# A change to a kernel

A Trainium2 kernel in Tile. Each change is traced through the code before it is run; then its result is given, and at the end why.

## The inputs

From the reference program:

~~~python
kernel_name = 'mk_macaron_d1_jaxref_r8_032874'
_drawn_inputs = setup_inputs
def setup_inputs(seed: int=0):
    np.random.seed(seed)
    _w = jnp.asarray
    def _L0_attn_setup():
        import jax, jax.numpy as jnp
        import numpy as np
        BATCH, SEQ, D_MODEL, N_HEADS, D_HEAD = (2, 256, 256, 16, 128)
        ATTN_SCALE = np.sqrt(D_HEAD).astype(np.float32)
        IGNORE = jnp.float32(-100000.0)
        key = jax.random.key(seed)
        ks = jax.random.split(key, 5)
        init = 1.0 / np.sqrt(D_MODEL)
        return {'x': jax.random.normal(ks[0], (BATCH, SEQ, D_MODEL), jnp.float32), 'W_Q': jax.random.normal(ks[1], (N_HEADS, D_MODEL, D_HEAD), jnp.float32) * init, 'W_K': jax.random.normal(ks[2], (N_HEADS, D_MODEL, D_HEAD), jnp.float32) * init, 'W_V': jax.random.normal(ks[3], (N_HEADS, D_MODEL, D_HEAD), jnp.float32) * init, 'W_O': jax.random.normal(ks[4], (N_HEADS, D_HEAD, D_MODEL), jnp.float32) * init, 'b_Q': jnp.zeros((N_HEADS, D_HEAD), jnp.float32), 'b_K': jnp.zeros((N_HEADS, D_HEAD), jnp.float32), 'b_V': jnp.zeros((N_HEADS, D_HEAD), jnp.float32), 'b_O': jnp.zeros((D_MODEL,), jnp.float32)}
    _L0_attn_in = _L0_attn_setup()
    def _L0_ffn_setup():
        import jax, jax.numpy as jnp
        import numpy as np
        H = 256
        E = 8
        TOP_K = 2
        I_MOE = 176
        I_SH = 704
        BS, NT = (2, 64)
        key = jax.random.key(seed)
        ks = jax.random.split(key, 7)
        s = lambda d: (1.0 / np.sqrt(d)).astype(np.float32)
        return {'hidden_states': jax.random.normal(ks[0], (BS, NT, H), jnp.float32), 'gate_w': jax.random.normal(ks[1], (E, H), jnp.float32) * s(H), 'w1': jax.random.normal(ks[2], (E, 2 * I_MOE, H), jnp.float32) * s(H), 'w2': jax.random.normal(ks[3], (E, H, I_MOE), jnp.float32) * s(I_MOE), 'shared_gate_up_w': jax.random.normal(ks[4], (2 * I_SH, H), jnp.float32) * s(H), 'shared_down_w': jax.random.normal(ks[5], (H, I_SH), jnp.float32) * s(I_SH), 'shared_gate_w': jax.random.normal(ks[6], (1, H), jnp.float32) * s(H)}
    _L0_ffn_in = _L0_ffn_setup()
    _d = {'L0_attn_x': _L0_attn_in['x'], 'L0_attn_W_Q': _L0_attn_in['W_Q'], 'L0_attn_W_K': _L0_attn_in['W_K'], 'L0_attn_W_V': _L0_attn_in['W_V'], 'L0_attn_W_O': _L0_attn_in['W_O'], 'L0_attn_b_Q': _L0_attn_in['b_Q'], 'L0_attn_b_K': _L0_attn_in['b_K'], 'L0_attn_b_V': _L0_attn_in['b_V'], 'L0_attn_b_O': _L0_attn_in['b_O'], 'L0_ffn_gate_w': _L0_ffn_in['gate_w'], 'L0_ffn_w1': _L0_ffn_in['w1'], 'L0_ffn_w2': _L0_ffn_in['w2'], 'L0_ffn_shared_gate_up_w': _L0_ffn_in['shared_gate_up_w'], 'L0_ffn_shared_down_w': _L0_ffn_in['shared_down_w'], 'L0_ffn_shared_gate_w': _L0_ffn_in['shared_gate_w']}
    _x0 = _d['L0_attn_x']
    _d['L0_attn_x'] = jax.random.normal(jax.random.fold_in(jax.random.key(seed), 1), (4, 256, 256), dtype=_x0.dtype)
    del _x0
    return _d
def setup_inputs(seed=0):
    import zlib
    import numpy as np
    out = dict(_drawn_inputs(seed))
    spreads = {'L0_attn_b_Q': (0.0, 0.1),
     'L0_attn_b_K': (0.0, 0.1),
     'L0_attn_b_V': (0.0, 0.1),
     'L0_attn_b_O': (0.0, 0.1)}
    factors = {}
    for name, (base, spread) in spreads.items():
        noise = np.random.default_rng([zlib.crc32(name.encode()), seed]).standard_normal(out[name].shape)
        drawn = base * np.exp(spread * noise) if base else spread * noise
        out[name] = jnp.asarray(drawn.astype(out[name].dtype))
    for name, factor in factors.items():
        out[name] = (out[name] * factor).astype(out[name].dtype)
    return out
~~~

## The kernel

This version passes the check below. Parts that the changes do not touch are left out, as marked.

~~~python
import math
from contextlib import ExitStack
import concourse.bass as bass
import concourse.tile as tile
from concourse import mybir
from concourse.masks import make_identity
from concourse._compat import with_exitstack
F32 = mybir.dt.float32
F32R = mybir.dt.float32r
BF16 = mybir.dt.bfloat16
I32 = mybir.dt.int32
AF = mybir.ActivationFunctionType
ALU = mybir.AluOpType
AX = mybir.AxisListType
P = 128
B, S, D = 4, 256, 256
H, DH = 16, 128
E, IM, ISH = 8, 176, 704
NT = B * S // P
TPB = 4
NB = NT // TPB
TB = TPB * P
DC = D // P
GU = 2 * IM
REST = IM - P
HALF = 64
NSC = ISH // P
# ... lines 28 to 39 stand in the diff
    ctx: ExitStack,
    tc: tile.TileContext,
    x,
    w_route,
    w_gu,
    w_down,
    w_sgu,
    w_sdown,
    w_heads,
# ... lines 49 to 52 left out
):
    nc = tc.nc
    const = ctx.enter_context(tc.tile_pool(name="const", bufs=1))
    work = ctx.enter_context(tc.tile_pool(name="work", bufs=2))
    small = ctx.enter_context(tc.tile_pool(name="small", bufs=1))
    psum = ctx.enter_context(tc.tile_pool(name="psum", bufs=2, space=bass.MemoryType.PSUM))
    dram = ctx.enter_context(tc.tile_pool(name="dram", bufs=1, space=bass.MemoryType.DRAM))
    def ps_a(name):
        return psum.tile([P, 512], F32, tag="a", name=name, bufs=4)
    def ps_b(name):
# ... lines 63 to 70 stand in the diff
        size = math.prod(shape)
        if dtype == BF16:
            size //= 2
        v = area[:, start : start + size]
        if dtype is not None:
            v = v.bitcast(dtype)
        if len(shape) == 2:
            v = v.rearrange("p (a b) -> p a b", b=shape[1])
        elif len(shape) == 3:
            v = v.rearrange("p (a b c) -> p a b c", b=shape[1], c=shape[2])
        return v
    W = DC * GH * DH
    m = {}
    def area(name, phase, size, dtype):
        return work.tile([P, size], dtype, tag=name, name=f"{name}_{phase}", bufs=1)
    def area_a(phase):
        t = area("area_a", phase, E * DC * GU, F32R)
# ... lines 88 to 95 left out
    def area_b(phase):
        t1 = area("area_b1", phase, 6 * TB, F32R)
        t2 = area("area_b2", phase, 5 * TB, F32 if phase == 2 else F32R)
        if phase != 2:
            m["hid"] = [carve((t1, t2)[i // 6], i % 6 * TB, [TB]) for i in range(11)]
            return
        m["wqk1"] = [[carve(t1, (q * 2 + i) * W, [DC, GH * DH]) for i in range(2)] for q in range(2)]
        m["z"].append([carve(t1, 4 * W + i * TB, [TB]) for i in range(2)])
        m["v"] = [carve(t2, 2 * b * TB, [TPB, GH * DH]) for b in range(2)]
        m["aT"] = [carve(t2, 4 * TB, [3 * P])]
    def area_c(phase):
        t1 = area("area_c1", phase, 2688, F32 if phase == 2 else F32R)
        t2 = area("area_c2", phase, 1536, F32)
        if phase == 2:
            m["q"] = [carve(t1, b * TB, [TB]) for b in range(2)]
            m["k"] = [carve(t1, (2 + b) * TB, [TB]) for b in range(2)]
            m["aT"].append(carve(t1, 4 * TB, [3 * P]))
            m["s"] = [carve(t2, b * 3 * P, [3, P]) for b in range(4)]
            return
# ... lines 115 to 122 stand in the diff
        m["at"] = carve(t2, 1024, [2, NT, E])
    xt = [keep(f"x{blk}", [P, TPB, D]) for blk in range(NB)]
    def load_x(blk, t0, t1):
        rows = slice((blk * TPB + t0) * P, (blk * TPB + t1) * P)
        nc.sync.dma_start(xt[blk][:, t0:t1, :], x[rows, :].rearrange("(t p) d -> p t d", p=P))
    cst = keep("cst", [P, sum(CONSTS.values())])
    part, at = {}, 0
    for name, size in CONSTS.items():
        part[name] = cst[:, at : at + size]
        at += size
    ident = part["ident"]
# ... lines 134 to 149 stand in the diff
    def router_weights():
        raw = staged("wr_raw", [P, DC, E + 1], w_route, nc.sync)
        split(raw, wr[0][:, :, : E + 1], wr[1][:, :, : E + 1])
    wsgu = [keep(f"wsgu{i}", [P, 11, DC, P], F32R) for i in range(2)]
    def sgu_weights(c):
        n = slice(c, min(c + 2, 11))
        raw = staged(f"sgu{c}", [P, n.stop - n.start, DC, P], w_sgu[:, n], nc.sync)
        split(raw, wsgu[0][:, n], wsgu[1][:, n])
    wsdown = [keep(f"wsdown{i}", [P, NSC + 1, D], F32R) for i in range(2)]
    def sdown_weights(c):
        n = slice(c, c + 2)
        raw = staged(f"sdown{c}", [P, 2, D], w_sdown[:, n], nc.sync)
        split(raw, wsdown[0][:, n], wsdown[1][:, n])
    one8 = keep("one8", [P, E])
    nc.gpsimd.memset(one8, 1.0)
    ones = keep("ones", [P, P], BF16)
    nc.gpsimd.memset(ones, 1.0)
    hid = [keep(f"hid{i}", [P, 2 * P]) for i in range(2)]
# ... lines 168 to 171 left out
    before = keep("before", [P, P], BF16)
    def gu_weights(n, e, lo_eng):
        raw = staged(f"w1_{n}_{e}", [P, DC * GU], w_gu[:, e, :], nc.sync)
        if n == 1:
            nc.scalar.copy(w1hi[:, e], raw)
        lo_eng.tensor_tensor(m["w1lo"][:, e], raw, w1hi[:, e], ALU.subtract)
    def down_weights(e, lo_eng):
        raw = staged(f"w2_{e}", [P, 2, D], w_down[e], nc.sync)
        split(raw, w2[0][:, e], w2[1][:, e], lo_eng)
    def passes(ps, ws, xs, start, stop):
        for i, (a, b) in enumerate(((0, 0), (0, 1), (1, 0))):
            nc.tensor.matmul(ps, ws[a], xs[b], start=start and i == 0, stop=stop and i == 2)
# ... lines 184 to 186 left out
    def stats(blk, n, tt):
        nm = f"{n}_{blk}"
        if tt == 0:
            mvs[blk] = small.tile([P, TPB, 2], F32, tag="mv", name=f"mv_{nm}", bufs=2)
        st = small.tile([P, 6], F32, tag="st", name=f"st_{nm}_{tt}", bufs=4)
        nc.vector.bn_stats(st, xt[blk][:, tt, :])
        return lambda: nc.vector.bn_aggr(mvs[blk][:, tt, :], st)
    def root(blk, n):
        rss[blk] = rs = small.tile([P, TPB], F32, tag="rs", name=f"rs_{n}_{blk}", bufs=2)
        nc.vector.tensor_scalar(rs, mvs[blk][:, :, 1], LN_EPS, None, ALU.add)
        nc.gpsimd.tensor_tensor(rs, rs, half, ALU.pow)
    def measure(blk, n):
        for f in [stats(blk, n, tt) for tt in range(TPB)]:
            f()
        root(blk, n)
    def norm(blk, n):
        xn[n, blk] = t = work.tile([P, TPB, D], F32, tag="xn", name=f"xn_{n}_{blk}", bufs=1)
        for tt in range(TPB):
            nc.vector.tensor_scalar(
                t[:, tt, :], xt[blk][:, tt, :], mvs[blk][:, tt, 0:1], rss[blk][:, tt : tt + 1],
                ALU.subtract, ALU.mult,
# ... lines 208 to 214 stand in the diff
        for dc in range(DC):
            for tt in range(TPB):
                nc.tensor.transpose(
                    pts[dc][:, tt * P : (tt + 1) * P], xn[n, blk][:, tt, dc * P : (dc + 1) * P], ident
                )
            nc.scalar.copy(xT[blk][0][:, dc, :], pts[dc])
            nc.vector.tensor_tensor(xT[blk][1][:, dc, :], pts[dc], xT[blk][0][:, dc, :], ALU.subtract)
    lg = {}
    lT = {}
    def stat(n, name, shape=(P, NT), dt=F32):
        return small.tile(list(shape), dt, tag=name, name=f"{name}_{n}")
    def logits(blk, n):
        pl = ps_b(f"pl_{n}_{blk}")
# ... lines 228 to 234 stand in the diff
        pt = ps_b(f"plt_{n}_{blk}")
        for tt in range(TPB):
            nc.tensor.transpose(
                pt[:, tt * 16 : tt * 16 + E + 1], lT[blk][: E + 1, tt * P : (tt + 1) * P],
                ident[: E + 1, : E + 1],
            )
        nc.vector.tensor_copy(
            lg[n][:, blk * TPB : (blk + 1) * TPB, :],
            pt[:, : TPB * 16].rearrange("p (t e) -> p t e", e=16)[:, :, : E + 1],
        )
    def route(n):
        lo = lg[n][:, :, :E]
        oh = stat(n, "oh", (P, 2, NT, E))
        gates = stat(n, "gates", (P, 3, NT))
        def spread(t):
            return t.unsqueeze(2).to_broadcast([P, NT, E])
        def first_max(src, k, oh_k):
            m = stat(n, f"m{k}")
            nc.vector.tensor_reduce(m, src, AX.X, ALU.max)
            eq = stat(n, "eq", (P, NT, E))
            nc.vector.tensor_tensor(eq, src, spread(m), ALU.is_equal)
            nc.vector.tensor_mul(eq, eq, rank)
            r = stat(n, "r")
            nc.vector.tensor_reduce(r, eq, AX.X, ALU.max)
# ... lines 259 to 264 stand in the diff
        both = stat(n, "both", (P, NT + 1, E), BF16)
        nc.vector.memset(both[:, NT, :], 0.0)
        nc.vector.tensor_tensor(both[:, :NT, :], oh[:, 0], oh[:, 1], ALU.add)
        nc.vector.tensor_sub(gates[:, 0, :], m1, m2)
        nc.vector.tensor_sub(gates[:, 1, :], m2, m1)
        nc.vector.tensor_copy(gates[:, 2, :], lg[n][:, :, E])
        nc.scalar.activation(gates, gates, AF.Tanh, scale=0.5)
        nc.vector.tensor_scalar(gates, gates, 0.25, 0.25, ALU.mult, ALU.add)
        yield gates, None, None
        pr = ps_b(f"pr_{n}")
        nc.tensor.matmul(
            pr[:, : (NT + 1) * E], before, both.rearrange("p t e -> p (t e)"), start=True, stop=False
        )
        for t in range(NT):
            nc.tensor.matmul(
                pr[:, (t + 1) * E : (NT + 1) * E].rearrange("p (t e) -> p t e", e=E),
                ones,
                both[:, t : t + 1, :].to_broadcast([P, NT - t, E]),
# ... lines 283 to 288 left out
        nc.vector.tensor_tensor(
            more, pr3[:, NT, :].unsqueeze(2).to_broadcast([P, E, NT]), thr, ALU.is_gt
        )
        nt_e = stat(n, "nt_e", (P, E))
        nc.vector.tensor_reduce(nt_e, more, AX.X, ALU.add)
        end = stat(n, "end", (P, E))
        nc.vector.tensor_tensor_scan(end, one8, nt_e, 0.0, ALU.mult, ALU.add)
        first = stat(n, "first", (P, E))
        nc.vector.tensor_sub(first, end, nt_e)
        nc.vector.scalar_tensor_tensor(
            rk, first.unsqueeze(1).to_broadcast([P, NT, E]), float(P), pr3[:, :NT, :],
            ALU.mult, ALU.add,
        )
        atk = m["at"]
        nc.vector.tensor_tensor(
            atk, oh, rk.unsqueeze(1).to_broadcast([P, 2, NT, E]), ALU.mult
        )
# ... lines 306 to 311 stand in the diff
        nc.vector.tensor_scalar(split_i[:, 1], slot_i, P - 1, None, ALU.bitwise_and)
# ... lines 313 to 321 stand in the diff
                place[:, ts].unsqueeze(2).to_broadcast([P, NT, P]),
                part["iota"].unsqueeze(1).to_broadcast([P, NT, P]),
                ALU.is_equal,
            )
        past = m["past"]
        nc.vector.tensor_tensor(
            past, parts[:, 0].unsqueeze(2).to_broadcast([P, 2 * NT, J]),
# ... lines 329 to 341 stand in the diff
            nc.tensor.matmul(
# ... lines 343 to 353 stand in the diff
            part["edge"][0:1].unsqueeze(2).to_broadcast([1, J, E]), ALU.is_le,
        )
        ex = stat(n, "ex", (1, J))
# ... lines 357 to 377 stand in the diff
        nc.scalar.copy(t[0], pt3)
        nc.vector.tensor_tensor(t[1], pt3, t[0], ALU.subtract)
    w1f = w1hi.rearrange("p e i -> p (e i)")
    w2f = [w.rearrange("p e c d -> p (e c d)") for w in w2]
    chosen = {}
    def expert_b(n, j, expert):
        if j % 4 == 0:
            n4 = min(4, SLOT_TILES - j)
            _, vals = nc.values_load_multi_w_load_instructions(
                expert[0:1, j : j + n4], engines=[mybir.EngineType.PE], min_val=0, max_val=E - 1,
                skip_runtime_bounds_check_because="a count of ones, cut at E - 1",
# ... lines 389 to 392 left out
        pg = ps_a(f"pg_{n}_{j}")
        for dc in range(DC):
# ... lines 395 to 403 left out
        nc.vector.tensor_mul(
            h[:, P:].rearrange("p (i r) -> p i r", i=2)[:, :, :REST],
            sl[:, P:].unsqueeze(1).to_broadcast([P, 2, REST]),
            pg[:, IM + P : GU].unsqueeze(1).to_broadcast([P, 2, REST]),
        )
    def expert_c(n, j):
        ph = ps_c(f"ph_{n}_{j}")
        for c in range(2):
            nc.tensor.transpose(
                ph[:, c * P : (c + 1) * P], hid[j % 2][:, c * P : (c + 1) * P], ident
            )
        t = m["hT"][j % 3]
        nc.scalar.copy(t.rearrange("p c t -> p (c t)"), ph[:, : 2 * P])
        nc.vector.tensor_tensor(m["hL"][j % 3], ph[:, :P], t[:, 0, :], ALU.subtract)
        nc.vector.tensor_tensor(t[HALF:, 1, :], ph[HALF:, P : 2 * P], t[HALF:, 1, :], ALU.subtract)
    def expert_d(n, j):
        e = chosen[j]
        py = ps_a(f"py_{n}_{j}")
        at = [bass.ds(e * (2 * D) + c * D, D) for c in range(2)]
        t = m["hT"][j % 3]
# ... lines 424 to 485 stand in the diff
        for i in range(2):
            nc.tensor.matmul(
                po[:, :D], m["hid"][0][:, cols], wsdown[i][:, NSC, :], start=i == 0, stop=False
            )
        for c in range(NSC):
            passes(
                po[:, :D], [t[:, cols] for t in m["hid"][2 * c + 1 : 2 * c + 3]],
                [w[:, c, :] for w in wsdown], False, c == NSC - 1,
            )
        xx = xt[blk][:, tt, :]
        t = blk * TPB + tt
        nc.vector.scalar_tensor_tensor(xx, po[:, :D], gates[:, 2, t : t + 1], xx, ALU.mult, ALU.add)
    bqkv = keep("bqkv", [P, 3, H])
    bq, bk, bv = (bqkv[:, i, :] for i in range(3))
    bo = keep("bo", [P, D])
    def biases():
        nc.sync.dma_start(bqkv, b_qkv)
        nc.sync.dma_start(bo, b_o.partition_broadcast(P))
# ... lines 504 to 512 stand in the diff
        h = g * GH + j
        w = m[f"wqk{g % 2}"]["qk".index(name)]
        pp = ps_a(f"p{name}_{blk}_{h}")
        for dc in range(DC):
            passes(
                pp, [t[:, dc, j * DH : (j + 1) * DH] for t in w], [t[:, dc, :] for t in xT[blk]],
                dc == 0, dc == DC - 1,
            )
        if name == "q":
            nc.scalar.activation(m["q"][i % 2], pp, AF.Identity, bias=bq[:, h : h + 1])
        else:
            nc.vector.tensor_scalar(m["k"][i % 2], pp, bk[:, h : h + 1], None, ALU.add)
    def values(i, b):
        g, blk, _ = units[i]
        pv = ps_a(f"pv_{blk}_{g}_{b}")
        for k in range(2):
            cols = slice((2 * b + k) * P, (2 * b + k + 1) * P)
# ... lines 530 to 538 left out
    def scores(i, b):
        o = b * S
        nm = f"{i}_{b}"
        q, k = m["q"][i % 2], m["k"][i % 2]
        ps = ps_b(f"ps_{nm}")
# ... lines 544 to 567 left out
    def turn_scores(i, b):
        pt = ps_c(f"pt_{i}_{b}")
# ... lines 570 to 577 left out
        g, blk, j = units[i]
# ... lines 579 to 590 left out
    def project_out(i, b):
        g, blk, _ = units[i]
# ... lines 593 to 600 left out
        xx = xt[blk][:, 2 * b : 2 * b + 2, :].rearrange("p t d -> p (t d)")
        nc.vector.tensor_add(xx, po, xx)
    def attention_step(i, extra=()):
        extra = dict(extra)
# ... lines 605 to 624 left out
                values(nxt, b)
        others(0)
        turn_scores(i, 0)
        turn_scores(i, 1)
        do(3)
        others(1)
        do(4)
        weigh(i)
# ... lines 633 to 660 stand in the diff
            "turn": lambda blk: turn(blk, n),
            "logits": lambda blk: logits(blk, n),
            "lturn": lambda blk: logits_turn(blk, n),
            "route": lambda _: routing(),
            "fetch": lambda _: first_fetches(),
            "a": lambda j: expert_a(n, j),
        }
        def planned(plan):
            return {
# ... lines 670 to 692 stand in the diff
        return plan
    def heads(g, *names):
        return [lambda n=n: load_head(g, n) for n in names]
    def splits(g, *names):
        return [lambda n=n: split_head(g, n) for n in names]
    for area_x in (area_a, area_b, area_c):
        area_x(1)
    load_x(0, 0, 2)
    load_x(0, 2, 4)
    measure(0, 1)
# ... lines 703 to 754 stand in the diff
    project(0, "k")
    values(0, 0)
    for tt in range(TPB):
        state1["come"](TPB + tt)
# ... lines 759 to 773 stand in the diff
                1: [(2, splits(g + 1, "k")), (5, heads(g + 1, "v"))],
                2: [(2, splits(g + 1, "v"))],
                3: [],
            }[r])
        if g > 0 and r == 0:
            also(extra, [(4, heads(g, "o"))])
        if g > 0 and r == 1:
            also(extra, [(1, splits(g, "o"))])
        if i == last:
            extra = {
# ... lines 784 to 830 stand in the diff
    from concourse.bass_utils import run_bass_kernel_spmd
    a = {n.removeprefix("L0_"): np.asarray(v) for n, v in inputs.items()}
    w1 = a["ffn_w1"].transpose(2, 0, 1)
    w1 = w1.reshape(DC, P, E, GU).transpose(1, 2, 0, 3)
    sgu = a["ffn_shared_gate_up_w"]
    g, u = sgu[:ISH], sgu[ISH:]
    n = NSC * P
    chunks = np.stack([g[:n].reshape(NSC, P, D), u[:n].reshape(NSC, P, D)], axis=1)
    sgu = np.concatenate([chunks.reshape(2 * n, D), g[n:], u[n:]], axis=0)
    sgu = sgu.reshape(2 * NSC + 1, P, DC, P).transpose(3, 0, 2, 1)
    route = np.concatenate([a["ffn_gate_w"], a["ffn_shared_gate_w"]], axis=0)
    w2 = a["ffn_w2"].transpose(0, 2, 1)
    rest = np.pad(w2[:, P:], ((0, 0), (0, HALF - REST), (0, 0)))
    down = np.stack([w2[:, :P], np.concatenate([rest, rest], axis=1)], axis=2)
    sdown = a["ffn_shared_down_w"].T
    sdown = np.concatenate([sdown, sdown[n:]], axis=0).reshape(NSC + 1, P, D).transpose(1, 0, 2)
    heads = [
# ... lines 848 to 851 left out
    heads = np.stack(heads, axis=1)
    arrays = {
        "x": a["attn_x"].reshape(B * S, D),
        "w_route": route.T.reshape(DC, P, E + 1).transpose(1, 0, 2),
        "w_gu": w1.reshape(P, E, DC * GU),
# ... lines 857 to 859 left out
        "w_heads": heads,
        "b_qkv": np.stack([a[f"attn_b_{n}"].T for n in "QKV"], axis=1),
        "b_o": a["attn_b_O"],
    }
    row = np.arange(P)
    consts = {
        "ident": np.eye(P),
        "before": row[:, None] < row[None, :],
        "iota": np.tile(row, (P, 1)),
        "mask": np.concatenate([NEG * (row[:, None] < row[None, :] - o) for o in (0, P, 0)], axis=1),
# ... lines 870 to 876 stand in the diff
    nc = bacc.Bacc("TRN2", target_bir_lowering=False, num_devices=1)
    args = [
        nc.dram_tensor(n, v.shape, mybir.dt.from_np(v.dtype), kind="ExternalInput").ap()
# ... lines 880 to 886 stand in the diff
~~~

## The check

Each version is built for the chip and then run in the instruction-level simulator with its race detector on. The run must end, and the outputs must be finite and agree with the reference within bounds. A version can fail by a data race, a semaphore race, a deadlock, NaN or inf, wrong values, a read of memory that it has not written, or a refusal by the build. The simulator fills memory that was never written with NaN and refuses most reads of bytes that still belong to an earlier tile. Tile gives a tile its slot at its first write; tiles of one tag take their slots in the order in which the code first writes them, while other ready work may be reordered; a deadlock over slots is found when the kernel is built.

## Change 1, to the kernel above

~~~diff
--- before.py
+++ after.py
@@ -28,12 +28,17 @@
 GH = 2
 NG = H // GH
 SLOT_TILES = 2 * NT + E - 1
+STEPS = 2 * (11 + TPB)
+SPAN = 2 * B * S
+XG = 6
+STAGES = 4
 NEG = -1.0e30
 LN_EPS = 1e-5
 SCALE = 1.0 / math.sqrt(DH)
 CONSTS = {
     "ident": P, "before": P, "iota": P, "mask": 3 * P, "rank": NT * E, "thr": E * NT,
-    "edge": SLOT_TILES, "tok": 2 * NT,
+    "edge": SLOT_TILES, "tok": 1 + 2 * NT,
+    "spare": SLOT_TILES,
 }
 @with_exitstack
 def tile_macaron(
@@ -63,8 +68,8 @@
         return psum.tile([P, 512], F32, tag="b", name=name)
     def ps_c(name):
         return psum.tile([P, 512], F32, tag="c", name=name)
-    normed = dram.tile([B * S, D], F32, name="normed")
-    results = dram.tile([SLOT_TILES * P, D], F32, name="results")
+    normed = dram.tile([B * S + 1, D], F32, name="normed")
+    results = dram.tile([1 + 2 * SPAN + SLOT_TILES * P, D], F32, name="results")
     def keep(name, shape, dtype=F32):
         return const.tile(list(shape), dtype, tag=name, name=name)
     def carve(area, start, shape, dtype=None):
@@ -115,8 +120,8 @@
         m["xgT"] = [[carve(t1, (b * 2 + i) * D, [DC, P]) for i in range(2)] for b in range(3)]
         m["hT"] = [carve(t1, 1536 + b * 384, [2, P]) for b in range(3)]
         m["hL"] = [carve(t1, 1536 + b * 384 + 256, [P]) for b in range(3)]
-        m["xg"] = [carve(t2, b * D, [D]) for b in range(4)]
-        m["y"] = [carve(t2, 1024 + b * D, [D]) for b in range(2)]
+        m["xg"] = [carve(t2, b * D, [D]) for b in range(XG)]
+        m["back"] = [carve(t2, b * 2 * D, [2, D]) for b in range(XG // 2)]
         J = SLOT_TILES
         m["past"] = carve(t2, 0, [2 * NT, J])
         m["here"] = carve(t2, 2 * NT * J, [2, 2 * NT, J], BF16)
@@ -134,16 +139,18 @@
     mask = part["mask"].rearrange("p (b k) -> p b k", k=P)
     rank = part["rank"].rearrange("p (t e) -> p t e", e=E)
     thr = part["thr"].rearrange("p (e j) -> p e j", e=E)
-    tok = part["tok"].rearrange("p (i t) -> p i t", i=2)
+    spare = part["spare"]
     def split(raw, hi, lo, lo_eng=None):
         nc.scalar.copy(hi, raw)
         (lo_eng or nc.vector).tensor_tensor(lo, raw, hi, ALU.subtract)
     def staged(name, shape, src, queue):
-        t = work.tile(shape, F32, tag="stage", name=name, bufs=3)
+        t = work.tile(shape, F32, tag="stage", name=name, bufs=STAGES)
         queue.dma_start(t, src)
         return t
     half = keep("half", [P, TPB])
     nc.gpsimd.memset(half, -0.5)
+    zero = keep("zero", [1, D])
+    nc.gpsimd.memset(zero, 0.0)
     wr = [keep(f"wr{i}", [P, DC, P], F32R) for i in range(2)]
     for i in range(2):
         nc.gpsimd.memset(wr[i].bitcast(F32), 0.0)
@@ -208,7 +215,7 @@
             )
         if n != 2:
             nc.sync.dma_start(
-                normed[blk * TB : (blk + 1) * TB, :].rearrange("(t p) d -> p t d", p=P), t
+                normed[1 + blk * TB : 1 + (blk + 1) * TB, :].rearrange("(t p) d -> p t d", p=P), t
             )
     def turn(blk, n):
         pts = [ps_b(f"lnp_{n}_{blk}_{dc}") for dc in range(DC)]
@@ -228,7 +235,7 @@
         for dc in range(DC):
             passes(pl, [w[:, dc, :] for w in wr], [t[:, dc, :] for t in xT[blk]], dc == 0, dc == DC - 1)
         lT[blk] = work.tile([P, TB], F32, tag="h", name=f"lT_{n}_{blk}")
-        nc.vector.tensor_copy(lT[blk][: E + 1, :], pl[: E + 1, :])
+        nc.scalar.copy(lT[blk][: E + 1, :], pl[: E + 1, :])
     def logits_turn(blk, n):
         if blk == 0:
             lg[n] = stat(n, "lg", (P, NT, E + 1))
@@ -259,6 +266,7 @@
             nc.vector.tensor_tensor(oh_k, eq, spread(r), ALU.is_equal)
             return m
         m1 = first_max(lo, 1, oh[:, 0])
+        yield gates, None, None
         rest = stat(n, "rest", (P, NT, E))
         nc.vector.scalar_tensor_tensor(rest, oh[:, 0], -3.0e38, lo, ALU.mult, ALU.add)
         m2 = first_max(rest, 2, oh[:, 1])
@@ -306,6 +314,7 @@
         slot_i = stat(n, "slot_i", (P, 2 * NT), I32)
         with nc.allow_low_precision("whole numbers below 4096"):
             nc.vector.tensor_reduce(slot_i, atk.rearrange("p k t e -> p (k t) e"), AX.X, ALU.add)
+        yield gates, None, None
         J = SLOT_TILES
         split_i = stat(n, "split_i", (P, 2, 2 * NT), I32)
         nc.vector.tensor_scalar(split_i[:, 0], slot_i, 7, None, ALU.logical_shift_right)
@@ -313,9 +322,10 @@
         parts = stat(n, "parts", (P, 2, 2 * NT))
         nc.vector.tensor_copy(parts, split_i)
         place = parts[:, 1]
-        yield gates, None, None
         lanes = work.tile([P, 2 * NT, P], BF16, tag="xn", name=f"lanes_{n}", bufs=1)
         for k in range(2):
+            if k:
+                yield gates, None, None
             ts = slice(k * NT, (k + 1) * NT)
             nc.vector.tensor_tensor(
                 lanes[:, ts, :],
@@ -329,13 +339,10 @@
             part["edge"].unsqueeze(1).to_broadcast([P, 2 * NT, J]), ALU.is_equal,
         )
         here = m["here"]
-        nc.vector.tensor_scalar(here[:, 0], past, tok[:, 0, 0:1], None, ALU.mult)
-        for k in range(2):
-            ts = slice(k * NT, (k + 1) * NT)
-            nc.vector.tensor_tensor(
-                here[:, 1, ts, :], past[:, ts], tok[:, 1, :].unsqueeze(2).to_broadcast([P, NT, J]),
-                ALU.mult,
-            )
+        nc.vector.tensor_scalar(here[:, 0], past, part["tok"][:, 0:1], None, ALU.mult)
+        nc.vector.tensor_tensor(
+            here[:, 1], past, part["tok"][:, 1:].unsqueeze(2).to_broadcast([P, 2 * NT, J]), ALU.mult
+        )
         yield gates, None, None
         pi = ps_b(f"pi_{n}")
         for t in range(2 * NT):
@@ -343,11 +350,20 @@
                 pi[:, : 2 * J].rearrange("p (i j) -> p i j", i=2),
                 lanes[:, t, :], here[:, :, t, :], start=t == 0, stop=t == 2 * NT - 1,
             )
-        token = stat(n, "token", (P, J), I32)
-        with nc.allow_low_precision("whole numbers below 1024"):
+        row = stat(n, "row", (P, J), I32)
+        with nc.allow_low_precision("whole numbers below 4096"):
             nc.vector.tensor_reduce(
-                token, pi[:, : 2 * J].rearrange("p (i j) -> p j i", i=2), AX.X, ALU.add
-            )
+                row, pi[:, : 2 * J].rearrange("p (i j) -> p j i", i=2), AX.X, ALU.add
+            )
+        source = stat(n, "source", (P, J), I32)
+        nc.vector.tensor_scalar(source, row, SPAN - 1, None, ALU.bitwise_and)
+        yield gates, None, source
+        rowf = stat(n, "rowf", (P, J))
+        nc.vector.tensor_copy(rowf, row)
+        alone = stat(n, "alone", (P, J))
+        nc.vector.scalar_tensor_tensor(alone, rowf, 0.0, spare, ALU.is_equal, ALU.mult)
+        target = stat(n, "target", (P, J), I32)
+        nc.vector.tensor_tensor(target, rowf, alone, ALU.add)
         done = stat(n, "done", (1, J, E))
         nc.vector.tensor_tensor(
             done, end[0:1].unsqueeze(1).to_broadcast([1, J, E]),
@@ -357,21 +373,21 @@
         nc.vector.tensor_reduce(ex, done, AX.X, ALU.add)
         expert = stat(n, "expert", (1, J), I32)
         nc.vector.tensor_scalar(expert, ex, float(E - 1), None, ALU.min)
-        yield gates, (expert, token), slot_i
-    def fetch(j, token):
+        yield gates, (expert, target), source
+    def fetch(j, source):
         nc.gpsimd.indirect_dma_start(
-            out=m["xg"][j % 4],
+            out=m["xg"][j % XG],
             out_offset=None,
             in_=normed[:, :],
-            in_offset=bass.IndirectOffsetOnAxis(ap=token[:, j : j + 1], axis=0),
-            bounds_check=B * S - 1,
+            in_offset=bass.IndirectOffsetOnAxis(ap=source[:, j : j + 1], axis=0),
+            bounds_check=B * S,
             oob_is_err=True,
         )
     def expert_a(n, j):
         pt = ps_b(f"pxg_{n}_{j}")
         for dc in range(DC):
             nc.tensor.transpose(
-                pt[:, dc * P : (dc + 1) * P], m["xg"][j % 4][:, dc * P : (dc + 1) * P], ident
+                pt[:, dc * P : (dc + 1) * P], m["xg"][j % XG][:, dc * P : (dc + 1) * P], ident
             )
         pt3 = pt[:, :D].rearrange("p (c t) -> p c t", c=DC)
         t = m["xgT"][j % 3]
@@ -424,62 +440,81 @@
         passes(py[:, :D], (t[:, 0, :], m["hL"][j % 3]), [w[:, at[0]] for w in w2f], True, False)
         for i in range(2):
             nc.tensor.matmul(py[:, :D], t[:, 1, :], w2f[i][:, at[1]], start=False, stop=i == 1)
-        nc.scalar.copy(m["y"][j % 2], py[:, :D])
-        nc.sync.dma_start(results[j * P : (j + 1) * P, :], m["y"][j % 2])
+        ys[j] = work.tile([P, D], F32, tag="stage", name=f"y_{n}_{j}", bufs=STAGES)
+        nc.scalar.copy(ys[j], py[:, :D])
+    ys = {}
+    sent = {}
+    def send(n, j, target):
+        sent[n, j] = s = nc.gpsimd.indirect_dma_start(
+            out=results[:, :],
+            out_offset=bass.IndirectOffsetOnAxis(ap=target[:, j : j + 1], axis=0),
+            in_=ys[j],
+            in_offset=None,
+            bounds_check=2 * SPAN + SLOT_TILES * P,
+            oob_is_err=True,
+        )
+        tc.declare_no_dep(s.ins, group=f"sent{n}", reason="the rows differ")
+        tc.add_to_no_dep_group(f"sent{n}", s.ins)
     back = {}
-    def fetch_back(t, n, slot):
-        for k in range(2):
-            if t < 2:
-                g = m["xg"][2 * t + k]
-            else:
-                g = work.tile([P, D], F32, tag="back", name=f"back_{n}_{t}_{k}", bufs=4)
-            back[t, k] = g
-            nc.gpsimd.indirect_dma_start(
-                out=g,
-                out_offset=None,
-                in_=results[:, :],
-                in_offset=bass.IndirectOffsetOnAxis(
-                    ap=slot[:, k * NT + t : k * NT + t + 1], axis=0
-                ),
-                bounds_check=SLOT_TILES * P - 1,
-                oob_is_err=True,
+    def fetch_back(t, n):
+        if t < XG // 2:
+            g = m["back"][t]
+        else:
+            g = work.tile([P, 2, D], F32, tag="stage", name=f"back_{n}_{t}", bufs=STAGES)
+        back[t] = g
+        rows = results[1 : 1 + 2 * SPAN, :].rearrange("(k r) d -> r k d", k=2)
+        load = nc.sync.dma_start(g, rows[t * P : (t + 1) * P])
+        for j in range(SLOT_TILES):
+            tc.add_manual_dep(
+                load.ins, sent[n, j].ins.name,
+                mybir.DependencyInfo(mybir.DependencyClass.Sync, mybir.DependencyReason.DATA),
+                reason="any tile may have a token's results",
             )
     def combine(t, gates):
         xx = xt[t // TPB][:, t % TPB, :]
         for k in range(2):
             nc.vector.scalar_tensor_tensor(
-                xx, back[t, k], gates[:, k, t : t + 1], xx, ALU.mult, ALU.add
-            )
+                xx, back[t][:, k, :], gates[:, k, t : t + 1], xx, ALU.mult, ALU.add
+            )
+    late = []
     def shared_up(blk, n):
         xs = xT[blk]
-        for i, c in enumerate((NSC, *range(NSC))):
-            nm = f"{n}_{blk}_{c}"
-            last = c == NSC
-            ps = []
-            for k in range(1 if last else 2):
-                p = ps_a(f"psh_{nm}_{k}")
-                for dc in range(DC):
-                    passes(
-                        p, [w[:, 2 * c + k, dc, :] for w in wsgu], [t[:, dc, :] for t in xs],
-                        dc == 0, dc == DC - 1,
-                    )
-                ps.append(p)
-                if k == 0 and not last:
-                    yield
-            h = work.tile([P, TB], F32, tag="h", name=f"h_{nm}")
-            hi = m["hid"][0 if last else 2 * c + 1]
-            if last:
-                up = slice(HALF, P)
-                nc.scalar.activation(h[up], ps[0][:HALF], AF.Silu)
-                nc.vector.tensor_mul(h[up], h[up], ps[0][up])
-                nc.vector.tensor_copy(hi[up], h[up])
-                nc.scalar.copy(hi[:HALF], hi[up])
-                nc.vector.tensor_tensor(hi[up], h[up], hi[up], ALU.subtract)
-            else:
-                nc.scalar.activation(h, ps[0], AF.Silu)
-                nc.vector.tensor_mul(h, h, ps[1])
-                split(h, hi, m["hid"][2 * c + 2])
+        def project_up(c, k):
+            p = ps_a(f"psh_{n}_{blk}_{c}_{k}")
+            for dc in range(DC):
+                passes(
+                    p, [w[:, 2 * c + k, dc, :] for w in wsgu], [t[:, dc, :] for t in xs],
+                    dc == 0, dc == DC - 1,
+                )
+            return p
+        def new_h(c):
+            return work.tile([P, TB], F32, tag="h", name=f"h_{n}_{blk}_{c}")
+        def finish_late():
+            while late:
+                late.pop()()
+        pg = project_up(NSC, 0)
+        yield
+        h, hi, up = new_h(NSC), m["hid"][0], slice(HALF, P)
+        nc.scalar.activation(h[up], pg[:HALF], AF.Silu)
+        nc.vector.tensor_mul(h[up], h[up], pg[up])
+        nc.vector.tensor_copy(hi[up], h[up])
+        nc.scalar.copy(hi[:HALF], hi[up])
+        late.append(lambda h=h, hi=hi: nc.vector.tensor_tensor(hi[up], h[up], hi[up], ALU.subtract))
+        for c in range(NSC):
+            pg = project_up(c, 0)
             yield
+            finish_late()
+            h = new_h(c)
+            nc.scalar.activation(h, pg, AF.Silu)
+            pu = project_up(c, 1)
+            yield
+            nc.vector.tensor_mul(h, h, pu)
+            hi, lo = m["hid"][2 * c + 1 : 2 * c + 3]
+            nc.scalar.copy(hi, h)
+            late.append(
+                lambda h=h, hi=hi, lo=lo: nc.vector.tensor_tensor(lo, h, hi, ALU.subtract)
+            )
+        finish_late()
     def shared_down(blk, n, tt, gates):
         cols = slice(tt * P, (tt + 1) * P)
         po = ps_c(f"pso_{n}_{blk}_{tt}")
@@ -504,9 +539,9 @@
     raws = {}
     def load_head(g, name):
         raws[name] = staged(f"w{name}_raw{g}", [P, 2, GH * DH], w_heads[g, "qkvo".index(name)], nc.sync)
-    def split_head(g, name):
+    def split_head(g, name, lo_eng=nc.gpsimd):
         w = {"q": m[f"wqk{g % 2}"][0], "k": m[f"wqk{g % 2}"][1], "v": m["wv"], "o": m["wo"]}[name]
-        split(raws[name], w[0], w[1], nc.gpsimd)
+        split(raws[name], w[0], w[1], lo_eng)
     units = [(g, blk, j) for g in range(NG) for blk in range(NB) for j in range(GH)]
     def project(i, name):
         g, blk, j = units[i]
@@ -633,28 +668,30 @@
         do(5)
     def add_bo(blk):
         nc.vector.tensor_add(xt[blk], xt[blk], bo.unsqueeze(1).to_broadcast([P, TPB, D]))
-    def up_then_down(blk, n, state):
-        yield from shared_up(blk, n)
-        for tt in range(TPB):
-            shared_down(blk, n, tt, state["gates"])
-            yield
+    def shared(n, state):
+        for blk in range(NB):
+            yield from shared_up(blk, n)
+            for tt in range(TPB):
+                shared_down(blk, n, tt, state["gates"])
+                yield
     def weave(main, steps, plan):
-        for i in range(steps):
-            if next(main, main) is main:
-                break
+        for i in steps:
+            next(main)
             for f in plan.get(i, ()):
                 f()
     def ffn(n, ahead, plan, tail_plan):
-        state = {}
+        state = state3 if n == 3 else {}
         def routing():
             if "steps" not in state:
                 state["steps"] = route(n)
-            state["gates"], tiles, state["slot"] = next(state["steps"])
+            state["gates"], tiles, source = next(state["steps"])
+            if source is not None:
+                state["source"] = source
             if tiles:
-                state["expert"], state["token"] = tiles
+                state["expert"], state["target"] = tiles
         def first_fetches():
-            for j in range(4):
-                fetch(j, state["token"])
+            for j in range(XG):
+                fetch(j, state["source"])
         act = {
             "measure": lambda blk: measure(blk, n),
             "norm": lambda blk: norm(blk, n),
@@ -670,23 +707,24 @@
                 k: [f if callable(f) else (lambda f=f: act[f[0]](f[1])) for f in fs]
                 for k, fs in plan.items()
             }
-        count = 11 + TPB
-        weave(up_then_down(0, n, state), count, planned(plan))
-        rest = up_then_down(1, n, state)
-        weave(rest, ahead, {k - count: v for k, v in planned(plan).items()})
+        main = shared(n, state)
+        weave(main, range(ahead), planned(plan))
         J = SLOT_TILES
-        for j in range(J + 2):
-            if j + 4 < J:
-                fetch(j + 4, state["token"])
+        for j in range(J + 3):
             if j < J:
                 expert_b(n, j, state["expert"])
             if 1 <= j <= J:
                 expert_c(n, j - 1)
             if j + 2 < J:
                 expert_a(n, j + 2)
-            if j >= 2:
+            if 2 <= j <= J + 1:
                 expert_d(n, j - 2)
-        weave(rest, count, tail_plan(state))
+            if j >= 3:
+                send(n, j - 3, state["target"])
+            if XG <= j + XG - 1 < J:
+                fetch(j + XG - 1, state["source"])
+        weave(main, range(STEPS - ahead), tail_plan(state))
+        next(main, None)
     def also(plan, more):
         for k, fs in more:
             plan.setdefault(k, []).extend(fs)
@@ -703,52 +741,55 @@
     nc.sync.dma_start(cst[:, :P], consts[:, :P])
     sgu_weights(10)
     router_weights()
-    norm(0, 1)
     sgu_weights(0)
     load_x(1, 0, 4)
     nc.sync.dma_start(cst[:, P:], consts[:, P:])
+    norm(0, 1)
     turn(0, 1)
+    measure(1, 1)
+    nc.sync.dma_start(normed[0:1, :], zero)
+    state1 = {}
+    state3 = {}
     def tail1(state):
-        gates, slot = state["gates"], state["slot"]
+        gates = state["gates"]
         def come(t):
             combine(t, gates)
             stats(t // TPB, 2, t % TPB)()
         state1.update(state, come=come)
         area_a(2)
-        for t in range(TPB):
-            fetch_back(t, 1, slot)
+        for t in range(NT):
+            fetch_back(t, 1)
+        for n in "qkvo":
+            load_head(0, n)
         return {
-            0: heads(0, "q", "k", "v"),
-            1: splits(0, "q"),
-            2: splits(0, "k"),
-            3: [lambda: come(0), *splits(0, "v"), *heads(0, "o")],
-            5: [lambda: come(1)],
-            6: splits(0, "o"),
-            7: [lambda: come(2)],
-            8: [lambda: come(3), lambda: root(0, 2)],
-            9: [lambda: [fetch_back(TPB + t, 1, slot) for t in range(TPB)], lambda: norm(0, 2)],
-            10: [lambda: turn(0, 2)],
+            1: [lambda: split_head(0, "q", nc.vector)],
+            2: [lambda: split_head(0, "k", nc.vector)],
+            3: [lambda: split_head(0, "v", nc.vector)],
+            4: [lambda: split_head(0, "o", nc.vector)],
+            5: [lambda: come(0)],
+            6: [lambda: come(1), lambda: come(2)],
+            7: [lambda: come(3), lambda: root(0, 2), lambda: norm(0, 2), lambda: turn(0, 2)],
         }
-    state1 = {}
     plan = {
-        0: [("measure", 1)],
-        1: [lambda: sgu_weights(2), ("norm", 1)],
-        2: [("turn", 1), ("logits", 0)],
+        0: [("norm", 1)],
+        1: [("turn", 1), lambda: sgu_weights(2)],
+        2: [("logits", 0)],
         3: [lambda: sgu_weights(4), ("lturn", 0)],
         4: [("logits", 1)],
-        5: [lambda: sgu_weights(6), ("lturn", 1)],
-        6: [("route", 0), lambda: nc.vector.tensor_copy(before, part["before"])],
-        7: [lambda: sgu_weights(8)],
-        8: [("route", 0), lambda: sdown_weights(4)],
-        9: [("route", 0), lambda: sdown_weights(0)],
-        10: [lambda: sdown_weights(2)],
+        5: [lambda: sgu_weights(6), ("lturn", 1), lambda: nc.vector.tensor_copy(before, part["before"])],
+        6: [("route", 0), lambda: sdown_weights(4)],
+        7: [("route", 0), lambda: sgu_weights(8)],
+        8: [("route", 0), lambda: sdown_weights(0)],
+        9: [("route", 0), lambda: sdown_weights(2)],
+        11: [("route", 0)],
         12: [("route", 0), ("fetch", 0), biases],
-        16: [("a", 0)],
-        17: [("a", 1)],
+        13: [("route", 0)],
+        20: [("a", 0)],
+        21: [("a", 1)],
     }
-    also(plan, [(3 + e, [lambda e=e: gu_weights(1, e, nc.gpsimd)]) for e in range(E)])
-    also(plan, [(8 + e, [lambda e=e: down_weights(e, nc.vector)]) for e in range(E)])
-    ffn(1, 3, plan, tail1)
+    also(plan, [(k, [lambda e=e: gu_weights(1, e, nc.gpsimd)]) for e, k in enumerate((2, 4, 10, 11, 12, 13, 14, 14))])
+    also(plan, [(k, [lambda e=e: down_weights(e, nc.gpsimd)]) for e, k in enumerate((11, 12, 13, 15, 16, 17, 18, 19))])
+    ffn(1, 22, plan, tail1)
     area_b(2)
     area_c(2)
     project(0, "q")
@@ -759,15 +800,13 @@
     root(1, 2)
     values(0, 1)
     last = len(units) - 1
-    attn_order = tc.manual_schedule(engines={mybir.EngineType.PE, mybir.EngineType.DVE, mybir.EngineType.Activation})
-    attn_order.__enter__()
     for i in range(last + 1):
         g, r = divmod(i, 4)
         extra = {}
         if i == 0:
-            extra = {1: [lambda: norm(1, 2)], 3: [lambda: turn(1, 2)], 5: [lambda: add_bo(0)]}
-        if i == 1:
-            extra = {5: [lambda: add_bo(1)]}
+            extra = {3: [lambda: norm(1, 2)], 5: [lambda: turn(1, 2)]}
+        if i in (3, 4):
+            extra = {5: [lambda: add_bo(i - 3)]}
         if g + 1 < NG:
             also(extra, {
                 0: [(2, heads(g + 1, "q", "k")), (5, splits(g + 1, "q"))],
@@ -784,47 +823,46 @@
                 2: [lambda: measure(0, 3)], 4: [lambda: norm(0, 3)], 5: [lambda: turn(0, 3)]
             }
         attention_step(i, extra)
-    attn_order.__exit__(None, None, None)
     for b in range(2):
         project_out(last - 1, b)
     for area_x in (area_a, area_b, area_c):
         area_x(3)
+    def write(t):
+        nc.sync.dma_start(out[t * P : (t + 1) * P, :], xt[t // TPB][:, t % TPB, :])
     def tail3(state):
-        gates, slot = state["gates"], state["slot"]
+        gates = state["gates"]
         def finish(t):
             combine(t, gates)
-            if t < TPB:
-                write(t)
+            write(t)
         for t in range(NT):
-            fetch_back(t, 3, slot)
+            fetch_back(t, 3)
         return {
-            3: [lambda: finish(0)],
-            5: [lambda: finish(1)],
-            6: [lambda: finish(2)],
+            5: [lambda: finish(0)],
+            6: [lambda: finish(1), lambda: finish(2)],
             7: [lambda: finish(3)],
-            8: [lambda: finish(4), lambda: write(4)],
-            9: [lambda: finish(5), lambda: write(5)],
-            10: [lambda: finish(6), lambda: write(6)],
-            11: [lambda: finish(7), lambda: write(7)],
         }
-    def write(t):
-        nc.sync.dma_start(out[t * P : (t + 1) * P, :], xt[t // TPB][:, t % TPB, :])
     plan = {
         0: [("measure", 1)],
         1: [("logits", 0)],
-        2: [("norm", 1)],
-        3: [("lturn", 0)],
-        4: [("turn", 1)],
+        2: [("norm", 1), ("lturn", 0)],
+        3: [("turn", 1)],
         5: [("logits", 1)],
         6: [("lturn", 1)],
         7: [("route", 0)],
+        8: [("route", 0)],
         9: [("route", 0)],
         10: [("route", 0)],
-        13: [("route", 0), ("fetch", 0)],
-        15: [("a", 0), ("a", 1)],
+        11: [("route", 0)],
+        12: [("route", 0), ("fetch", 0)],
+        13: [("route", 0)],
+        19: [("a", 0)],
+        20: [("a", 1)],
     }
-    also(plan, [(3 + e, [lambda e=e: gu_weights(3, e, nc.gpsimd)]) for e in range(E)])
-    ffn(3, 3, plan, tail3)
+    also(plan, [(4 + e, [lambda e=e: gu_weights(3, e, nc.gpsimd)]) for e in range(E)])
+    ffn(3, 22, plan, tail3)
+    for t in range(TPB, NT):
+        combine(t, state3["gates"])
+        write(t)
 def kernel(**inputs):
     import numpy as np
     import concourse.bacc as bacc
@@ -870,7 +908,11 @@
         "rank": np.tile(E - np.arange(E), (P, NT)),
         "thr": np.tile(P * np.arange(NT), (P, E)),
         "edge": np.tile(np.arange(SLOT_TILES), (P, 1)),
-        "tok": np.concatenate([row[:, None].repeat(NT, axis=1), np.tile(P * np.arange(NT), (P, 1))], axis=1),
+        "tok": np.concatenate(
+            [1 + row[:, None], np.tile(np.concatenate([P * np.arange(NT), SPAN + P * np.arange(NT)]), (P, 1))],
+            axis=1,
+        ),
+        "spare": 1 + 2 * SPAN + row[:, None] + P * np.arange(SLOT_TILES),
     }
     arrays["consts"] = np.concatenate([consts[n] for n in CONSTS], axis=1).astype(np.float32)
     arrays = {f"in_{n}": np.ascontiguousarray(v) for n, v in arrays.items()}
@@ -880,7 +922,7 @@
         for n, v in arrays.items()
     ]
     out = nc.dram_tensor("out", (B * S, D), F32, kind="ExternalOutput").ap()
-    with tile.TileContext(nc) as tc:
+    with tile.TileContext(nc) as tc, tc.manual_schedule(engines={mybir.EngineType.PE, mybir.EngineType.DVE, mybir.EngineType.Activation}):
         tile_macaron(tc, *args, out)
     r = run_bass_kernel_spmd(nc, [arrays], core_ids=[0])
     return r.results[0]["out"].reshape(B, S, D)
~~~

### Trace

1. The diff in order.
- Constants: STEPS = 30, SPAN = 2048, XG = 6, STAGES = 4; `tok` becomes 17 columns, `spare` 23.
- DRAM: `normed` has 1025 rows, `results` has 1 + 4096 + 2944 = 7041.
- Area c2: `xg` has six parts, `back` three; `y` goes.
- `staged` has four buffers of tag `stage`; `zero` is new; `normed` writes shift by one row.
- `lT` is copied by ScalarE.
- `route` has more yields and makes `row`, `source`, `target`.
- `fetch` reads `source`; `expert_d` writes a `stage` tile `ys[j]`; `send` scatters it.
- `fetch_back` is a plain load into `m["back"]` or a `stage` tile.
- `shared_up` delays subtractions; `split_head` takes an engine; `weave` and `ffn` count steps differently.
- The startup order, both tails and both plans change.
- PE, DVE and Activation are under `manual_schedule` for the whole kernel.

2. Index encoding. The first `here` plane holds 1 + p, at most 128. The second holds 128t or 2048 + 128t, at most 2944 = 23·128. Both are exact in BF16. Their sum is 1..1024 for choice 0 and 2049..3072 for choice 1. `SPAN - 1` = 2047 as a mask gives 1..1024 for both. An empty slot gives 0, the zero row. `bounds_check=B * S` is 1024, the last of 1025 rows. This closes.

3. Scatter targets. An empty slot takes `spare`, from 4097 to 4097 + 127 + 128·22 = 7040, which equals 4096 + 2944. Real rows are distinct per token and choice, and spares are distinct per lane and tile. The Trainium skill's DMA page requires unique scatter indices; these are unique, within one DMA and between DMAs.

4. Reading back. `rows = results[1 : 1 + 2 * SPAN, :]` with k=2 puts row 1 + r at k = 0 and row 2049 + r at k = 1. Trip t = 0 reads r 0..127 and t = 7 reads 896..1023, all targets of real tokens. All 23 sends are named by `tc.add_manual_dep`, so the loads have an order after the no-dep group's writes. No unwritten row is read.

5. Area c2. Size 1536 holds six parts of 256 and three of 512. `past` ends at 368, `here` at 736, and `at` lies in 1024..1152. The new `xg[4]` covers `at`, but `atk` is read before `slot_i`, and `fetch` is written after the sixth route step; Tile tracks those overlapping uses.

6. Yields. The new route stops after m1, after the gates, after `slot_i`, before the second lanes half, after `here`, after `source`, and at the end: seven. Plan 1 calls it at 6, 7, 8, 9, 11, 12, 13, and plan 3 at 7 to 13. The fetch at 12 follows the sixth call in both, when `state["source"]` exists. `shared_down` first runs at step 11, after the gates at 7 or 8.

7. Shared steps. One block has 11 up yields and 4 down yields, so two have 30. With `ahead` = 22 the last trip is i = 21, the seventh of block 1, where `pu` for c = 2 has been projected and its multiply not yet issued. Does that held bank of tag `a` block the experts? Four banks minus one leave three, and each `pg_j` and `py_j` is consumed in its own stage. A free-pool allocation closes this. The remaining 8 steps are tail 0..7; `next(main, None)` ends it.

8. The `stage` tag in the expert loop. `expert_d(j-2)` writes `ys[j-2]`, and `send(j-3)` frees the earlier one. Two or three of four slots are in use, and the sends need only `target`. It drains: after j = 25, `ys[22]` is sent.

9. The `stage` tag in `tail1`. `weave(main, range(STEPS - ahead), tail_plan(state))` evaluates `tail1` before any tail step. It runs `for t in range(NT): fetch_back(t, 1)`. With `if t < XG // 2`, t = 0, 1, 2 go to `m["back"]`. The trips t = 3, 4, 5, 6, 7 each take a tile of tag `stage`: five tiles for four slots. After them `for n in "qkvo": load_head(0, n)` writes four more of the same tag.

10. Does a slot come free before one is needed? First writes within the tag follow code order: back_3, back_4, back_5, back_6, back_7, then raw q, k, v, o. After all `ys` tiles are freed, back_3 to back_6 hold all four slots. back_7 needs one of those released, and raw q must come after it. The only reader of back_3 is `combine(3, gates)`, in `come(3)` at tail step 7; back_4 and later are read only in the later loop `state1["come"](TPB + tt)`.

11. What stands before `come(3)` on DVE? Tail step 1 has `lambda: split_head(0, "q", nc.vector)`, which issues `nc.scalar.copy(hi, raw)` and a DVE subtraction of `raw`. Steps 2 to 4 do the same for k, v and o. The new line `with tile.TileContext(nc) as tc, tc.manual_schedule(...)` keeps DVE and Activation in the written order, so `combine(3)` cannot overtake the q subtraction. The subtraction waits for raw q's load, which waits for a slot behind back_7, which waits for back_3's release, which waits for `combine(3)`. That is a closed cycle.

12. Can another part break it? `m["back"]` takes only three results, and the first combines, `come(0)` to `come(2)`, read those and release no `stage` slot. They too come after all four splits, at steps 5 and 6. Freeing older `ys` or weight tiles does not help, since step 10 already counts all four slots as free at the start. If the head loads could be placed ahead of the back loads the cycle would vanish, but one tag's tiles are first written in code order.

13. The tail of n = 3. It also has five back tiles in four slots, but no head load follows. `finish(3)` at step 7 depends only on back_3, and its release admits back_7 before `combine(7)`. No cycle there.

14. Remaining places. `zero` is memset before the row-0 store, on a different row from the `norm` stores. The fetch reads all of `normed`, after both. `lT` from PSUM by ScalarE is a legal read. In `shared_up`, each delayed subtraction runs before the h two turns later needs a slot: `finish_late()` precedes `new_h`. `add_bo` at i = 3, 4 is called inside the same trip, so its lambda sees the right i.

15. Weighing. Index encoding, scatter bounds and yield counts agree. The slot cycle in `tail1` follows from fixed counts and written order on every schedule, and would be met while the kernel is built. The forecast is a deadlock over the `stage` slots; the residual doubt is whether the scheduler would let the head loads go first.

Verdict before the run: it deadlocks (chance of passing: 12 in 100).

### Result

The version deadlocked.

~~~text
DeadlockException: Deadlock detected!
Tile back_1_7_1565 (needed by I-1566, InstDMACopy from kernel.py::466) is waiting for a slot of tag 'stage' of pool 'work' (bufs=4); all of that tag's slots are held by back_1_3_1557, back_1_4_1559, back_1_5_1561, back_1_6_1563.
If the tiles on a line above must be live at the same time, raise bufs= for their tag or give some of them another tag.
  line 925, in kernel: with tile.TileContext(nc) as tc, tc.manual_schedule(engines={mybir.EngineType.PE, mybir.EngineType.DVE, mybir.EngineType.Activation}):
~~~

## Why change 1 failed

Another version passed the same check. Against the failing version:

~~~diff
--- before.py
+++ after.py
@@ -757,18 +757,25 @@
             stats(t // TPB, 2, t % TPB)()
         state1.update(state, come=come)
         area_a(2)
-        for t in range(NT):
-            fetch_back(t, 1)
         for n in "qkvo":
             load_head(0, n)
+        for t in range(3):
+            fetch_back(t, 1)
+        def prepare(name, *ts):
+            split_head(0, name, nc.vector)
+            for t in ts:
+                fetch_back(t, 1)
         return {
-            1: [lambda: split_head(0, "q", nc.vector)],
-            2: [lambda: split_head(0, "k", nc.vector)],
-            3: [lambda: split_head(0, "v", nc.vector)],
-            4: [lambda: split_head(0, "o", nc.vector)],
+            1: [lambda: prepare("q", 3)],
+            2: [lambda: prepare("k", 4)],
+            3: [lambda: prepare("v", 5)],
+            4: [lambda: prepare("o", 6)],
             5: [lambda: come(0)],
             6: [lambda: come(1), lambda: come(2)],
-            7: [lambda: come(3), lambda: root(0, 2), lambda: norm(0, 2), lambda: turn(0, 2)],
+            7: [
+                lambda: come(3), lambda: fetch_back(7, 1), lambda: root(0, 2), lambda: norm(0, 2),
+                lambda: turn(0, 2),
+            ],
         }
     plan = {
         0: [("norm", 1)],
@@ -834,12 +841,12 @@
         def finish(t):
             combine(t, gates)
             write(t)
-        for t in range(NT):
+        for t in range(7):
             fetch_back(t, 3)
         return {
             5: [lambda: finish(0)],
             6: [lambda: finish(1), lambda: finish(2)],
-            7: [lambda: finish(3)],
+            7: [lambda: finish(3), lambda: fetch_back(7, 3)],
         }
     plan = {
         0: [("measure", 1)],
~~~

The message reports that `back_1_7` waits for a `stage` slot, and that `back_1_3` to `back_1_6` hold all four. In `tail1`, `for t in range(NT): fetch_back(t, 1)` runs first. With `if t < XG // 2`, trips 0 to 2 use `m["back"]`, while trips 3 to 7 need five tiles of a tag with STAGES = 4. Then `load_head` asks for four more.

`back_1_3` is freed only by `come(3)` at tail step 7. The splits of steps 1 to 4 are written before it, and the kernel-wide `tc.manual_schedule` holds DVE to that order. The splits need the raw head tiles. By the settled rule that tiles of one tag are first written in code order, those tiles stand behind `back_1_7`. The message names the waiting tile and the holders; the path through the splits is likely, read from the code.

The repair calls `load_head` first. It fetches back 3, 4, 5 and 6 one at a time after the q, k, v and o splits, and moves `fetch_back(7, 1)` behind `come(3)`. Every release is then written before the tile that needs the slot, so the cycle is cured rather than hidden.

On a chip. The build stops while the instructions are being ordered, so no program exists and nothing reaches a chip.

The trace in hindsight. The forecast was right. Steps 9 to 11 decided it: five `stage` tiles for four slots, the raw head tiles behind them, and `combine(3)` behind the DVE splits. The message names exactly the four holders and the waiting tile that step 10 gave. 

Step 13, on the n = 3 tail, remains untested in the form that change 1 gives that tail, since the build stopped at `back_1_7` and the passing version also delays `fetch_back(7, 3)`. The pass settles the doubts of steps 2 to 8 and 14 for the simulator, because those lines stand unchanged there.

To carry over. When loads are hoisted into a shared tag under a manual engine order, count the tiles of that tag written before the first release. Then check whether the instruction that releases one stands behind work needing a later tile of the same tag.
